# A change to a kernel

A Trainium2 kernel in raw Bass. Each change is traced through the code before it is run; then its result is given, and at the end why.

## The inputs

From the reference program:

~~~python
kernel_name = 'mk_metaformer_d2_conv_nhwc256_r4_c0e1d2'
~~~

The reference program's inputs, by name, type and shape:

~~~text
x: float32 [32, 16, 16, 64]
L0_conv_w1: float32 [3, 3, 64, 64]
L0_conv_b1: float32 [64]
L0_conv_w2: float32 [3, 3, 64, 64]
L0_conv_b2: float32 [64]
L0_ffn_router_w: float32 [8, 64]
L0_ffn_w1: float32 [8, 64, 64]
L0_ffn_b1: float32 [8, 64]
L0_ffn_w2: float32 [8, 64, 64]
L0_ffn_b2: float32 [8, 64]
L1_conv_Wd: float32 [8, 64, 64]
L1_conv_Wc: float32 [64, 512]
L1_conv_bc: float32 [64]
L1_ffn_Wr: float32 [64, 8]
L1_ffn_br: float32 [8]
L1_ffn_W1: float32 [8, 64, 64]
L1_ffn_b1: float32 [8, 64]
L1_ffn_g1: float32 [8, 64]
L1_ffn_be1: float32 [8, 64]
L1_ffn_m1: float32 [8, 64]
L1_ffn_v1: float32 [8, 64]
L1_ffn_W2: float32 [8, 64, 64]
L1_ffn_b2: float32 [8, 64]
L1_ffn_g2: float32 [8, 64]
L1_ffn_be2: float32 [8, 64]
L1_ffn_m2: float32 [8, 64]
L1_ffn_v2: float32 [8, 64]
L1_ffn_Wo: float32 [8, 64, 64]
L1_ffn_bo: float32 [8, 64]
~~~

## The kernel

This version passes the check below. Parts that the changes do not touch are left out, as marked.

~~~python
from contextlib import ExitStack
import concourse.bass as bass
from concourse import mybir
ALU = mybir.AluOpType
ACT = mybir.ActivationFunctionType
AX = mybir.AxisListType
F32 = mybir.dt.float32
F32R = mybir.dt.float32r
P = 128
B, H, W, C = 32, 16, 16, 64
E = 8
T = 4
NP = B // 2
KP = E // 2
CH = P * T
NB = NP // 2
T2 = 2 * T
# ... lines 18 to 21 left out
LAG = 4
NM = NB + LAG
# ... lines 24 to 26 left out
VECS = ["L0_ffn_b1", "L1_ffn_b1", "L1_ffn_g1", "L1_ffn_be1", "L1_ffn_m1", "L1_ffn_v1",
# ... lines 28 to 34 left out
def wait(eng, sem, value):
    if isinstance(value, int) and value <= 0:
        return
    eng.wait_ge(sem, value)
def rep(ap, axis, n):
    shape = list(ap.shape)
    shape[axis] = n
    return ap.broadcast_to(shape)
def metaformer_kernel(nc, a, out):
    ctx = ExitStack()
    with ctx:
        def sb(name, shape, dt=F32):
            return ctx.enter_context(nc.sbuf_tensor(name, shape, dt))
        sems = {}
# ... lines 49 to 59 stand in the diff
        two_ident = sb("two_ident", [P, C])
        half_mean = sb("half_mean", [P, P])
        sel_f = sb("sel_f", [P, KP, P])
        sel = sb("sel", [P, KP, P], F32R)
# ... lines 64 to 72 left out
        w1f = sb("w1f", [P, E * C])
        w1s = sb("w1s", [P, 2, E * C], F32R)
# ... lines 75 to 79 left out
        wdT = sb("wdT", [C, 8, 2, C])
# ... lines 81 to 95 stand in the diff
        veps = sb("veps", [P, 16])
# ... lines 97 to 107 left out
        YZ = sb("YZ", [P, NP, 2, C])
# ... lines 109 to 122 left out
        cs = sb("cs", [P, T2 * P], F32R)
# ... lines 124 to 129 stand in the diff
        one2 = sb("one2", [P, T2, E])
# ... lines 131 to 136 left out
        xcn = Zd[:, 0:NP // 2, :].rearrange("p i (u c) -> p (i u) c", c=C)
        xnc = YZ[:, :, :, :].rearrange("p (v i) t c -> p v (i t) c", v=2)
        hlc = xn[:, :, :].bitcast(F32R).rearrange("p (v i) (t s c) -> p v (i t) s c", v=2, t=2, s=2)
        fsum = sb("fsum", [P, T2, C])
        feat = Td[:, 8:10, :].rearrange("p i (u c) -> p (i u) c", u=2)
        featT = Td[0:C, 0:4, :].rearrange("p i n -> p (i n)")
        fl = sb("fl", [P, 4, T, E])
# ... lines 144 to 150 stand in the diff
        S = sem
        x_in = [S(f"x_in{g}") for g in range(NG)]
        x_first = [S(f"x_first{half}") for half in range(2)]
# ... lines 154 to 159 stand in the diff
        conv_wT, conv_wTs, conv_v, conv_vs = S("conv_wT"), S("conv_wTs"), S("conv_v"), S("conv_vs")
# ... lines 161 to 233 left out
        mix_centred = S("mix_centred")
# ... lines 235 to 241 stand in the diff
        conv_copied = S("conv_copied")
        mix_back_done = S("mix_back_done")
        mix_added = S("mix_added")
        ffn_T = S("ffn_T")
        ffn_T_copied = S("ffn_T_copied")
        batch_sum = S("batch_sum")
        rt_tensor = S("rt_tensor")
        rt_logits = S("rt_logits")
        rt_vector = S("rt_vector")
        rt_scalar = S("rt_scalar")
        rt_exp_table = S("rt_exp_table")
        rt_spread = S("rt_spread")
        rt_copied_vector = S("rt_copied_vector")
        rt_copied_scalar = S("rt_copied_scalar")
        const_added = S("const_added")
        layer1_done = S("layer1_done")
        layer1_relu = S("layer1_relu")
        layer2_done = S("layer2_done")
        layer2_scaled = S("layer2_scaled")
        layer3_done = S("layer3_done")
        ffn_y_copied = S("ffn_y_copied")
        ffn_y_back = S("ffn_y_back")
        ffn_added = S("ffn_added")
        stored = S("stored")
        x_dram = a["x"].rearrange("b h w c -> (b h w c)").rearrange("(i p n) -> p i n", p=P, n=T * C)
        o_dram = out.rearrange("b h w c -> (b h w c)").rearrange("(i p n) -> p i n", p=P, n=T * C)
        def blk(t, b):
            return t[:, bass.ds(2 * b, 2), :].rearrange("p i (t c) -> p (i t) c", c=C)
        def slots(g):
            return slice(0 if g < NB else T2, T2 if g < LAG else 2 * T2)
# ... lines 272 to 282 left out
        def halves(j):
            return slice(C * j, C * (j + 1))
# ... lines 285 to 288 left out
        def _(sp):
            for half in range(2):
                first = slice(GP // 2 * half, GP // 2 * (half + 1))
                sp.dma_start(x[:, first, :], x_dram[:, first, :]).then_inc(x_first[half], 16)
            for g in range(1, NG):
# ... lines 294 to 300 stand in the diff
            for half in range(2):
                s = slice(C * half, C * (half + 1))
                sp.dma_start(vec_rows[ROW_GB1:ROW_GB1 + 1, s], a["L0_conv_b1"].rearrange("(a c) -> a c", a=1)).then_inc(w_vec, 16)
                sp.dma_start(vec_rows[ROW_GB2:ROW_GB2 + 1, s], a["L0_conv_b2"].rearrange("(a c) -> a c", a=1)).then_inc(w_vec, 16)
                sp.dma_start(vec_rows[ROW_ROUTER:NROWS, s], a["L0_ffn_router_w"]).then_inc(w_vec, 16)
            sp.dma_start(vec_rows[ROW_BC:ROW_BC + 1, 0:C], a["L1_conv_bc"].rearrange("(a c) -> a c", a=1)).then_inc(w_vec, 16)
            for half in range(2):
                s = slice(C * half, C * (half + 1))
                sp.dma_start(w1f[s, :].rearrange("p (e h) -> p e h", e=E), a["L0_ffn_w1"].rearrange("e c h -> c e h")).then_inc(w_moe, 16)
                sp.dma_start(b2rows[E * half:E * (half + 1), :], a["L0_ffn_b2"]).then_inc(w_moe, 16)
                sp.dma_start(w2[s, :, :], a["L0_ffn_w2"].rearrange("(k two) h c -> two h k c", two=2)[half]).then_inc(w_moe, 16)
                sp.dma_start(wd[s, :, :], a["L1_conv_Wd"].rearrange("(k two) c e -> two c k e", two=2)[half]).then_inc(w_conv, 16)
            sp.dma_start(wc[:, :, :], a["L1_conv_Wc"].rearrange("o (d e) -> o d e", d=8)).then_inc(w_conv, 16)
# ... lines 314 to 331 stand in the diff
            g.memset(neg_half[:, :], -0.5).then_inc(consts, 1)
            g.memset(pos_half[:, :], 0.5).then_inc(consts, 1)
            g.memset(eps_vec[:, 0:T2], EPS_C).then_inc(consts, 1)
# ... lines 335 to 341 stand in the diff
            g.memset(half_mean[:, :], 0.0).then_inc(consts, 1)
# ... lines 343 to 354 left out
            fill(ident[:, :], 1.0, 0, [[-1, P]]).then_inc(consts, 1)
# ... lines 356 to 361 left out
            for base in (0, -E):
# ... lines 363 to 369 stand in the diff
                g.tensor_scalar(veps[:, :], mv2[:, gr % 2, :, 1], EPS_C, None, ALU.add).then_inc(tok_var_eps, 1)
# ... lines 371 to 402 left out
            for i, (n, bn) in enumerate((("1", bn1), ("2", bn2))):
                pool.wait_ge(bn_pow, i + 1)
                k = 2 + 4 * i
                g.tensor_tensor(bn[:, 0, :], bn_t[:, 2 * i + 1, :], col("L1_ffn_g" + n), ALU.mult).then_inc(bn_step, 1)
                g.tensor_tensor(bn_t[:, 2 * i, :], col("L1_ffn_b" + n), col("L1_ffn_m" + n), ALU.subtract).then_inc(bn_step, 1)
                pool.wait_ge(bn_step, k + 2)
                g.tensor_tensor(bn_t[:, 2 * i + 1, :], bn_t[:, 2 * i, :], bn[:, 0, :], ALU.mult).then_inc(bn_step, 1)
                pool.wait_ge(bn_step, k + 3)
                g.tensor_tensor(bn[:, 1, :], bn_t[:, 2 * i + 1, :], col("L1_ffn_be" + n), ALU.add).then_inc(bn_step, 1)
# ... lines 412 to 419 stand in the diff
# ... lines 420 to 422 left out
                gx = blk(xn, b).rearrange("p (i t) c -> p i t c", t=T)
                gb = rep(gate[:, 2 * b:2 * b + 2, :].rearrange("p i (o c) -> p i o c", o=1), 2, T)
                g.tensor_tensor(gx, gx, gb, ALU.mult).then_inc(gated, 1)
                pool.wait_ge(gated, b)
                g.tensor_tensor(blk(x, b), blk(x, b), blk(xn, b), ALU.add).then_inc(x1_ready, 1)
# ... lines 428 to 473 left out
            def mix_rstd(g_):
                sl = slots(g_)
# ... lines 476 to 479 left out
                g.tensor_tensor(veps[:, sl], mv[:, sl, 1], eps_vec[:, sl], ALU.add).then_inc(mix_var_eps, 1)
                pool.wait_ge(mix_var_eps, g_ + 1)
# ... lines 482 to 488 stand in the diff
# ... lines 489 to 491 left out
# ... lines 492 to 498 stand in the diff
                    pool.wait_ge(mix_normed, g_)
                    g.tensor_tensor(fsum[:, :, :], fsum[:, :, :], xnc[:, (g_ - 1) % 2, T2:2 * T2], ALU.add).then_inc(batch_sum, 1)
            pool.wait_ge(rt_vector, R_CTAB)
            ct = rep(ctab[:, :].rearrange("p (o n) -> p o n", o=1), 1, 2)
            with g.Fori(0, NB) as b:
                g.tensor_tensor(x[:, bass.ds(2 * b, 2), :], x[:, bass.ds(2 * b, 2), :], ct, ALU.add).then_inc(const_added, 1)
        @block.vector
        def _(dve):
            v = nc.vector
            def over(col, n, c=C):
                return rep(col.rearrange("p (n o) -> p n o", o=1), 2, c)
# ... lines 510 to 679 left out
            def mix_stat(g_, part):
                b, s0 = (g_ - LAG, T2) if part else (g_, 0)
# ... lines 682 to 686 left out
                if part:
                    dve.wait_ge(mix_added, 2 * b + 2)
# ... lines 689 to 695 stand in the diff
# ... lines 696 to 707 left out
            def mix_sub(g_):
# ... lines 709 to 722 stand in the diff
                i = 2 * b + q
                dve.wait_ge(mix_back_done, i + 1)
                v.tensor_tensor(x[:, i, :], x[:, i, :], bank[4 + q][:, 0:T * C], ALU.add).then_inc(mix_added, 1)
# ... lines 726 to 813 left out
            for half in range(2):
                flat = b2sel[halves(half), :, :, :].rearrange("p k s e -> p (k s e)")
                step = 2 * E + 2
# ... lines 817 to 822 stand in the diff
            v.tensor_tensor(gx, gx, gb, ALU.mult).then_inc(first_x1, 1)
            dve.wait_ge(first_x1, 1)
            v.tensor_tensor(blk(x, 0), blk(x, 0), blk(xn, 0), ALU.add).then_inc(first_x1, 1)
# ... lines 826 to 829 left out
# ... lines 830 to 836 stand in the diff
# ... lines 837 to 898 left out
            for b in range(NM - 2):
# ... lines 900 to 904 left out
                if b + 3 < NM:
                    mix_aggr(b + 3)
# ... lines 907 to 917 stand in the diff
            rstep(R_FEATT, v.tensor_copy(featT[:, :], bank[1][0:C, :]))
            dve.wait_ge(rt_logits, 1)
            brb = rep(br[:, :].rearrange("p (o e) -> p o e", o=1), 1, T)
            rstep(R_LOG, v.tensor_tensor(fl[:, 0], bank[0][:, 0:T * E].rearrange("p (t e) -> p t e", t=T), brb, ALU.add))
            dve.wait_ge(rt_vector, R_LOG)
            rstep(R_MAX, v.tensor_reduce(fm[:, 0, :], fl[:, 0], AX.X, ALU.max))
            dve.wait_ge(rt_vector, R_MAX)
# ... lines 925 to 927 left out
            dve.wait_ge(rt_vector, R_SUM)
            rstep(R_REC, v.reciprocal(fm[:, 2, :], fm[:, 1, :]))
            dve.wait_ge(rt_vector, R_REC)
            rstep(R_W, v.tensor_tensor(fl[:, 3], fl[:, 2], over(fm[:, 2, :], T, E), ALU.mult))
            dve.wait_ge(rt_vector, R_W)
# ... lines 933 to 973 stand in the diff
            def z_diagonals(gr):
                act_e.wait_ge(Z0_ready, gr + 1)
                act_e.wait_ge(diag_zero, 1)
                for j in range(2):
                    last = s.activation(on_diag(Zd, gr, j), YZ[halves(j), GP * gr:GP * (gr + 1), 1, :], ACT.Copy)
# ... lines 979 to 1031 left out
            act_e.wait_ge(cols_ready, 1)
# ... lines 1033 to 1040 stand in the diff
            act_e.wait_ge(conv_wT, 1)
            s.activation(wdT[:, :, 0, :], bank[6][0:C, :].rearrange("p (d c) -> p d c", d=8), ACT.Copy).then_inc(conv_wTs, 1)
            ns_copy(7)
            gate_relu(0)
            s.activation(wdT[:, :, 1, :], bank[6][0:C, :].rearrange("p (d c) -> p d c", d=8), ACT.Copy).then_inc(conv_wTs, 1)
            gate_tanh(0)
            ns_copy(8)
            s.activation(wcT[:, :, :].rearrange("p d c -> p (d c)"), bank[7][0:C, :], ACT.Copy).then_inc(conv_wTs, 1)
# ... lines 1049 to 1063 left out
            def evac_c(b, q):
# ... lines 1065 to 1067 left out
                s.activation(cs[:, CH * q:CH * (q + 1)], bank[6 + q][:, :], ACT.Copy).then_inc(weights_T_copied, 1)
            def evac_y(b, q):
                act_e.wait_ge(second_done, KP * (2 * b + q + 1))
                wait(act_e, moe_y_back, 2 * b + q - 1)
                s.activation(yTs[:, q, :], bank[4 + q][:, 0:2 * P], ACT.Copy).then_inc(moe_y_copied, 1)
            def gelu(b, n):
                N = 8 * b + n
                act_e.wait_ge(hidden_done, N + 1)
# ... lines 1076 to 1087 stand in the diff
                act_e.wait_ge(mix_T, i + 1)
                wait(act_e, conv_done, i - 1)
                src = bank[6 + q][:, :].rearrange("p (t i r w) -> p i r w t", t=T, i=2, r=H)
                for j in range(2):
                    dst = xp[:, 2 * q + j, 1:H + 1, 1:W + 1].rearrange("p r (w t) -> p r w t", t=T)
                    last = s.activation(dst, src[:, j], ACT.Copy)
                last.then_inc(mix_padded, 1)
            def mix_bias(b, q):
                i = 2 * b + q
# ... lines 1097 to 1105 stand in the diff
# ... lines 1106 to 1144 left out
            for b in range(NM - 1):
                if b + 1 < NB:
                    mix_pad(b + 1, 0)
                if 0 <= b < NB:
# ... lines 1149 to 1195 stand in the diff
            def rows_out(gr):
# ... lines 1197 to 1360 left out
            def moe_second(b, n):
# ... lines 1362 to 1369 left out
                for half in range(2):
                    last = t.matmul(bank[4 + q][C * half:C * (half + 1), 0:2 * P], w2[:, k, :],
                                    scaled[:, n % 2, 2 * P * half:2 * P * (half + 1)], start=False, stop=(k == KP - 1))
                last.then_inc(second_done, 1)
            def back(yt, s_yT, s_yo, b, q):
                pe.wait_ge(s_yT, 2 * b + q + 1)
                o = bank[4 + q][:, 2 * P:4 * P].rearrange("p (h j c) -> p j h c", h=2, j=2)
# ... lines 1377 to 1395 stand in the diff
                wait(pe, conv_copied, i - 1)
                for d, (dx, dy) in enumerate(DIRECTIONS):
                    src = xp[:, 2 * q:2 * q + 2, 1 - dy:1 - dy + H, 1 - dx:1 - dx + W]
                    last = t.matmul(bank[q][:, :], vconv[:, d, :, :].rearrange("p s c -> p (s c)"), src,
                                    start=(d == 0), stop=(d == 7))
                last.then_inc(conv_done, 1)
            def mix_back(b, q):
# ... lines 1403 to 1407 left out
                for j in range(T):
# ... lines 1409 to 1426 stand in the diff
            for b in range(NB):
                more = b + 1 < NB
                for n in range(8):
# ... lines 1430 to 1441 left out
                    if n == 3 and b:
# ... lines 1443 to 1450 stand in the diff
                back(yTs, moe_y_copied, moe_y_back, b, 0)
            moe_second(NB - 1, 6)
            moe_second(NB - 1, 7)
            back(yTs, moe_y_copied, moe_y_back, NB - 1, 1)
            pe.wait_ge(hidden_gelu, 8 * NB)
            pe.wait_ge(hidden_scaled, 8 * NB)
            for b in range(NM - 3):
# ... lines 1458 to 1472 stand in the diff
                    for k in range(KP):
# ... lines 1474 to 1571 stand in the diff
        'L1_ffn_be2', 'L1_ffn_m2', 'L1_ffn_v2', 'L1_ffn_Wo', 'L1_ffn_bo']
# ... lines 1573 to 1592 left out
~~~

## The check

Each version is built for the chip and then run in the instruction-level simulator with its race detector on. The run must end, and the outputs must be finite and agree with the reference within bounds. A version can fail by a data race, a semaphore race, a deadlock, NaN or inf, wrong values, a read of memory that it has not written, or a refusal by the build. The simulator fills memory that was never written with NaN and refuses most reads of bytes that still belong to an earlier tile. The race detector takes semaphore waits and drains, with what follows from them, as order. Queue order serves between TensorE's matmuls and transposes, except in the row-tile case below; on another engine it does not order a compute instruction's write after an earlier compute instruction's read, whatever the distance. It also counts as data races, when nothing orders them, two engines on one PSUM bank and 32-partition quadrant, reads included; two matmuls from different row tiles of one tiling mode into one bank and quadrant; and two Pool instructions in which different Q7 cores both read or both write the same 16 partitions, the cores being counted from each operand's start partition. A wait on an engine's compute instruction covers its earlier compute instructions. Most reads of SBUF or PSUM bytes last written under another tensor's name are refused, padding included.

## Change 1, to the kernel above

~~~diff
--- before.py
+++ after.py
@@ -49,11 +49,12 @@
         def sem(name):
             sems[name] = ctx.enter_context(nc.semaphore(name))
             return sems[name]
-        bank = [ctx.enter_context(nc.psum_tensor(f"bank{i}", [P, 512], F32)) for i in range(8)]
+        pair = [ctx.enter_context(nc.psum_tensor(f"pair{i}", [P, 2, 512], F32)) for i in range(4)]
+        bank = [pair[i // 2][:, i % 2, :] for i in range(8)]
         x = sb("x", [P, NP, T * C])
         xn = sb("xn", [P, NP, T * C])
         gate = sb("gate", [P, NP, C])
-        xs_ffn = sb("xs_ffn", [P, NB, T2 * P], F32R)
+        xs_ffn = sb("xs_ffn", [P, NB, CH])
         ident = sb("ident", [P, P])
         two_ident15 = sb("two_ident15", [P, C])
         same_img = sb("same_img", [P, P])
@@ -81,15 +82,16 @@
         wcT = sb("wcT", [C, 8, C])
         vconv = sb("vconv", [P, 8, 2, C], F32R)
         f1f = sb("f1f", [P, E * C])
-        f1s = sb("f1s", [P, 2, E * C], F32R)
-        f2 = sb("f2", [P, KP, P])
+        f2 = sb("f2", [P, KP, C])
         fo = sb("fo", [P, KP, C])
+        fo2 = sb("fo2", [P, E, C])
         bo = sb("bo", [2 * E, C])
         wr = sb("wr", [C, E])
         br = sb("br", [P, E])
         bn1 = sb("bn1", [P, 2, KP])
         bn2 = sb("bn2", [P, 3, KP])
         bn_t = sb("bn_t", [P, 4, KP])
+        neg_shift2 = sb("neg_shift2", [P, KP, 2])
         stats = sb("stats", [P, 16, 6])
         mv2 = sb("mv", [P, 2, 16, 2])
         mv = mv2[:, 0]
@@ -124,6 +126,9 @@
         act = sb("act", [P, 2, CH])
         scaled = sb("scaled", [P, 2, CH])
         yTs = sb("yTs", [P, 2, 2 * P])
+        hid1 = sb("hid1", [P, 2, 2, CH])
+        hid2 = sb("hid2", [P, 2, 2, CH])
+        yTf = sb("yTf", [P, 2, 2 * P])
         lg = sb("lg", [P, T2, E])
         tmp = sb("tmp", [P, T2, E])
         one1 = sb("one1", [P, T2, E])
@@ -144,7 +149,7 @@
         fm = sb("fm", [P, 4, T])
         whl = sb("whl", [P, T, 2, E], F32R)
         wT = sb("wT", [2 * E, T * P], F32R)
-        wspread = YZ[:, :, :, :].rearrange("p (k i) t c -> p k (i t c)", k=KP)
+        wspread = YZ[:, :, :, :].rearrange("p (k i) t c -> p k (i t c)", k=KP).rearrange("p k (u t n) -> p k u t n", u=2, t=T)
         b2sel = sb("b2sel", [P, KP, 2, E])
         u16 = sb("u16", [2 * E, C])
         ctab = sb("ctab", [P, T * C])
@@ -154,6 +159,7 @@
         w_gate, w_moe, w_conv, w_ffn, w_vec = S("w_gate"), S("w_moe"), S("w_conv"), S("w_ffn"), S("w_vec")
         consts, consts_v, zeroed = S("consts"), S("consts_v"), S("zeroed")
         vecs_ready, cols_ready = S("vecs_ready"), S("cols_ready")
+        neg_shift_dup = S("neg_shift_dup")
         w_hi, w_lo, f2_scaled, b2_sel, diag_zero = (S(n) for n in ("w_hi", "w_lo", "f2_scaled", "b2_sel", "diag_zero"))
         own_zero = S("own_zero")
         bn_step, bn_pow, s2_spread = S("bn_step"), S("bn_pow"), S("s2_spread")
@@ -235,7 +241,6 @@
         mix_normed = S("mix_normed")
         mix_high_ready = S("mix_high_ready")
         mix_low_ready = S("mix_low_ready")
-        mix_low_last = S("mix_low_last")
         mix_T = S("mix_T")
         mix_padded = S("mix_padded")
         conv_done = S("conv_done")
@@ -294,7 +299,7 @@
                 sp.dma_start(x[:, GP * g:GP * (g + 1), :], x_dram[:, GP * g:GP * (g + 1), :]).then_inc(x_in[g], 16)
             sp.dma_start(gw1[:, :], a["L0_conv_w1"][1, 1]).then_inc(w_gate, 16)
             sp.dma_start(gw2[:, :], a["L0_conv_w2"][1, 1]).then_inc(w_gate, 16)
-            sp.wait_ge(zeroed, 3)
+            sp.wait_ge(zeroed, 2)
             for name in VECS:
                 sp.dma_start(vec_rows[ROW[name]:ROW[name] + KP, :],
                              a[name].rearrange("(k two) h -> k (two h)", two=2)).then_inc(w_vec, 16)
@@ -314,18 +319,27 @@
             for half in range(2):
                 s = slice(C * half, C * (half + 1))
                 sp.dma_start(f1f[s, :].rearrange("p (e h) -> p e h", e=E), a["L1_ffn_W1"].rearrange("e c h -> c e h")).then_inc(w_ffn, 16)
-                sp.dma_start(f2[s, :, s], a["L1_ffn_W2"].rearrange("(k two) h o -> two h k o", two=2)[half]).then_inc(w_ffn, 16)
+                sp.dma_start(f2[s, :, :], a["L1_ffn_W2"].rearrange("(k two) h o -> two h k o", two=2)[half]).then_inc(w_ffn, 16)
                 sp.dma_start(fo[s, :, :], a["L1_ffn_Wo"].rearrange("(k two) h c -> two h k c", two=2)[half]).then_inc(w_ffn, 16)
+                sp.dma_start(fo2[s, :, :], a["L1_ffn_Wo"].rearrange("e h c -> h e c")).then_inc(w_ffn, 16)
             for part in range(2):
                 sp.dma_start(bo[E * part:E * (part + 1), :], a["L1_ffn_bo"]).then_inc(w_ffn, 16)
             sp.dma_start(wr[:, :], a["L1_ffn_Wr"]).then_inc(w_ffn, 16)
             sp.dma_start(br[:, :], rep(a["L1_ffn_br"].rearrange("(a e) -> a e", a=1), 0, P)).then_inc(w_ffn, 16)
-            with sp.Fori(0, NP) as i:
-                sp.wait_ge(ffn_added, i + 1)
-                sp.dma_start(o_dram[:, bass.ds(i, 1), :], x[:, bass.ds(i, 1), :]).then_inc(stored, 16)
-            sp.wait_ge(stored, 16 * NP)
-        R_FEAT, R_FEATT, R_LOG, R_MAX, R_SUB, R_SUM, R_REC, R_W, R_WH, R_WL, R_U16, R_CTAB = range(1, 13)
-        W_GATE, W_VEC, W_MOE, W_CONV, W_FFN = 32, 16 * (len(VECS) + 7), 96, 48, 16 * 10
+            for b in range(NB):
+                sp.wait_ge(ffn_added, b + 1)
+                sp.dma_start(o_dram[:, 2 * b:2 * b + 2, :], x[:, 2 * b:2 * b + 2, :]).then_inc(stored, 16)
+            sp.wait_ge(stored, 16 * NB)
+        R_U16, R_FEAT, R_FEATT, R_LOG, R_MAX, R_SUB, R_SUM, R_REC, R_W, R_WH, R_WL, R_CTAB = range(1, 13)
+        W_GATE, W_VEC, W_MOE, W_CONV, W_FFN = 32, 16 * (len(VECS) + 7), 96, 48, 16 * 12
+        def pair_of(product, n):
+            if product == "layer1":
+                at = 2 * n - 1 + max(0, (n - 3) // 4) if n else 0
+            elif product == "layer2":
+                at = 2 * n + 2 + max(0, (n - 2) // 4)
+            else:
+                at = 9 * n + 13
+            return pair[(3, 1, 0)[at % 3]]
         @block.gpsimd
         def _(pool):
             g = nc.gpsimd
@@ -335,7 +349,6 @@
             g.memset(eps_vec[:, T2:2 * T2], EPS_T).then_inc(consts, 1)
             g.memset(vec_rows[:, :], 0.0).then_inc(zeroed, 1)
             g.memset(b2rows[:, :], 0.0).then_inc(zeroed, 1)
-            g.memset(f2[:, :, :], 0.0).then_inc(zeroed, 1)
             g.memset(ident[:, :], 0.0).then_inc(consts, 1)
             g.memset(two_ident15[:, :], 0.0).then_inc(consts, 1)
             g.memset(two_ident[:, :], 0.0).then_inc(consts, 1)
@@ -363,7 +376,7 @@
                 pool.wait_ge(consts, n)
                 fill(sel_f[:, :, :].rearrange("p k (u h) -> p k u h", u=2), 1.0, base, [[-2, KP], [-1, 2], [0, C]]).then_inc(consts, 1)
                 n += 1
-            pool.wait_ge(zeroed, 3)
+            pool.wait_ge(zeroed, 2)
             def tok_rstd(gr):
                 pool.wait_ge(tok_mean_var, gr + 1)
                 wait(pool, tok_rstd_ready, gr)
@@ -412,8 +425,7 @@
             pool.wait_ge(bn_step, 10)
             g.tensor_scalar(bn2[:, 2, :], bn2[:, 1, :], -1.0, None, ALU.mult).then_inc(bn_step, 1)
             for i, (lo, src, high) in enumerate(((router[:, 1, :], cols[:, ROW_ROUTER:NROWS], router[:, 0, :]),
-                                                 (w1s[:, 1, :], w1f[:, :], w1s[:, 0, :]),
-                                                 (f1s[:, 1, :], f1f[:, :], f1s[:, 0, :]))):
+                                                 (w1s[:, 1, :], w1f[:, :], w1s[:, 0, :]))):
                 pool.wait_ge(w_hi, i + 1)
                 g.tensor_tensor(lo, src, high.bitcast(F32), ALU.subtract).then_inc(w_lo, 1)
             def moe_x1(b):
@@ -482,7 +494,7 @@
                 wait(pool, mix_normed, g_ - 1)
                 g.tensor_tensor(rstdc[:, g_ % 2, sl], veps[:, sl], neg_half[:, sl], ALU.pow).then_inc(mix_rstd_ready, 1)
             def mix_low(g_):
-                sl = slots(g_)
+                sl = slice(0, T2)
                 pool.wait_ge(mix_high_ready, g_ + 1)
                 g.tensor_tensor(hlc[:, g_ % 2, sl, 1, :], xnc[:, g_ % 2, sl], hlc[:, g_ % 2, sl, 0, :].bitcast(F32),
                                 ALU.subtract).then_inc(mix_low_ready, 1)
@@ -492,7 +504,7 @@
             for g_ in range(2, NM + 1):
                 if g_ < NM:
                     mix_rstd(g_)
-                if g_ - 1 < NM - 1:
+                if g_ - 1 < NB:
                     mix_low(g_ - 1)
                 if LAG <= g_ - 1 < NM - 2:
                     wait(pool, batch_sum, g_ - 1 - LAG)
@@ -689,7 +701,8 @@
                 else:
                     dve.wait_ge(moe_added, 2 * b + 2)
                 for t in range(T2):
-                    last = v.bn_stats(stats[:, s0 + t, :], blk(x, b)[:, t, :])
+                    at = 2 * (t % T) + t // T if part else t
+                    last = v.bn_stats(stats[:, s0 + at, :], blk(x, b)[:, t, :])
                 last.then_inc(mix_slot_stats, 1)
             def mix_aggr(g_):
                 dve.wait_ge(mix_slot_stats, min(g_ + 1, NB) + max(g_ + 1 - LAG, 0))
@@ -709,14 +722,20 @@
                 dve.wait_ge(mix_mean_var, g_ + 1)
                 wait(dve, mix_normed, g_)
                 for b, s0 in mix_parts(g_):
-                    last = v.tensor_tensor(xcn[:, s0:s0 + T2], blk(x, b), over(mv[:, s0:s0 + T2, 0], T2), ALU.subtract)
+                    if s0:
+                        xb = blk(x, b).rearrange("p (i t) c -> p t i c", t=T)
+                        mean = rep(mv[:, s0:s0 + T2, 0].rearrange("p (t i o) -> p t i o", t=T, o=1), 3, C)
+                        last = v.tensor_tensor(xcn[:, s0:s0 + T2].rearrange("p (t i) c -> p t i c", t=T), xb, mean, ALU.subtract)
+                    else:
+                        last = v.tensor_tensor(xcn[:, 0:T2], blk(x, b), over(mv[:, 0:T2, 0], T2), ALU.subtract)
                 last.then_inc(mix_centred, 1)
             def mix_mult(g_):
                 sl = slots(g_)
                 dve.wait_ge(mix_centred, g_ + 1)
                 dve.wait_ge(mix_rstd_ready, g_ + 1)
-                wait(dve, mix_low_ready, g_ - 1)
-                wait(dve, mix_high_ready, g_ - 1)
+                wait(dve, mix_low_ready, min(g_ - 1, NB))
+                wait(dve, mix_high_ready, min(g_ - 1, NB))
+                wait(dve, ffn_T, g_ - 1 - LAG)
                 wait(dve, batch_sum, g_ - 1 - LAG)
                 v.tensor_tensor(xnc[:, g_ % 2, sl], xcn[:, sl], over(rstdc[:, g_ % 2, sl], sl.stop - sl.start), ALU.mult).then_inc(mix_normed, 1)
             def mix_add(b, q):
@@ -817,6 +836,9 @@
                 for part in range(2):
                     first = E * part + half
                     v.tensor_copy(flat[:, first:first + (KP - 1) * step + 1:step], bn2[halves(half), 1, :]).then_inc(b2_sel, 1)
+            for half in range(2):
+                for two in range(2):
+                    v.tensor_copy(neg_shift2[halves(half), :, two], bn2[halves(two), 2, :]).then_inc(neg_shift_dup, 1)
             dve.wait_ge(gate_ready, 1)
             gx = blk(xn, 0).rearrange("p (i t) c -> p i t c", t=T)
             gb = rep(gate[:, 0:2, :].rearrange("p i (o c) -> p i o c", o=1), 2, T)
@@ -830,7 +852,9 @@
             row_sums(3)
             dve.wait_ge(s2_spread, 1)
             dve.wait_ge(w_ffn, W_FFN)
-            v.tensor_tensor(f2[:, :, :], f2[:, :, :], bank[6][:, :].rearrange("p (k n) -> p k n", n=P), ALU.mult).then_inc(f2_scaled, 1)
+            for j in range(2):
+                s2 = bank[6][halves(j), :].rearrange("p (k n) -> p k n", n=P)[:, :, halves(j)]
+                v.tensor_tensor(f2[halves(j), :, :], f2[halves(j), :, :], s2, ALU.mult).then_inc(f2_scaled, 1)
             dve.wait_ge(conv_vs, 1)
             v8 = bank[7][:, :].rearrange("p (d o) -> p d o", d=8)
             v.tensor_tensor(vconv[:, :, 1, :], v8, vconv[:, :, 0, :].bitcast(F32), ALU.subtract).then_inc(conv_vs, 1)
@@ -907,11 +931,10 @@
                 mix_mult(b + 2)
                 if b + 3 < NM:
                     mix_sub(b + 3)
-            dve.wait_ge(mix_high_ready, NM)
-            sl, u = slots(NM - 1), (NM - 1) % 2
-            v.tensor_tensor(hlc[:, u, sl, 1, :], xnc[:, u, sl], hlc[:, u, sl, 0, :].bitcast(F32), ALU.subtract).then_inc(mix_low_last, 1)
             def rstep(n, ins):
                 ins.then_inc(rt_vector, 1)
+            dve.wait_ge(rt_tensor, 1)
+            rstep(R_U16, v.tensor_tensor(u16[:, :], bank[4][0:2 * E, 0:C], bo[:, :], ALU.add))
             dve.wait_ge(rt_tensor, 2)
             rstep(R_FEAT, v.tensor_copy(feat[:, :, :].rearrange("p t c -> p (t c)"), bank[0][:, 0:T * C]))
             dve.wait_ge(rt_tensor, 3)
@@ -933,41 +956,38 @@
             rstep(R_WH, v.tensor_copy(whl[:, :, 0, :], fl[:, 3]))
             dve.wait_ge(rt_vector, R_WH)
             rstep(R_WL, v.tensor_tensor(whl[:, :, 1, :], fl[:, 3], whl[:, :, 0, :].bitcast(F32), ALU.subtract))
-            rstep(R_U16, v.tensor_tensor(u16[:, :], bank[4][0:2 * E, 0:C], bo[:, :], ALU.add))
-            dve.wait_ge(rt_spread, 1)
-            v.tensor_copy(wspread[:, 0, :], bank[0][:, :]).then_inc(rt_copied_vector, 1)
-            def ffn_scale(b, n):
+            def spread_in(k):
+                dve.wait_ge(rt_spread, k + 1)
+                v.tensor_copy(wspread[:, k].rearrange("p u t n -> p (u t n)"), bank[4][:, :]).then_inc(rt_copied_vector, 1)
+            def ffn_scale(n):
                 k = n % KP
-                dve.wait_ge(layer2_done, 8 * b + n + 1)
-                wait(dve, layer3_done, 8 * b + n - 1)
-                v.scalar_tensor_tensor(out=scaled[:, n % 2, :], in0=bank[2 + n % 2][:, :], scalar=bn2[:, 2, k:k + 1],
-                                       in1=wspread[:, k, :], op0=ALU.max, op1=ALU.mult).then_inc(layer2_scaled, 1)
-            def ffn_add(b, q):
-                dve.wait_ge(ffn_y_back, 2 * b + q + 1)
+                dve.wait_ge(layer2_done, n + 1)
+                wait(dve, layer3_done, n - 1)
+                if k % 2:
+                    dve.wait_ge(rt_copied_scalar, k // 2 + 1)
+                else:
+                    dve.wait_ge(rt_copied_vector, k // 2 + 1)
+                for u in range(2):
+                    h = pair_of("layer2", n)[:, u, :].rearrange("p (j n) -> p j n", j=2)
+                    w = rep(wspread[:, k, u].rearrange("p (o t) n -> p o (t n)", o=1), 1, 2)
+                    v.scalar_tensor_tensor(out=hid2[:, n % 2, u, :].rearrange("p (j n) -> p j n", j=2), in0=h,
+                                           scalar=neg_shift2[:, k, u:u + 1], in1=w, op0=ALU.max, op1=ALU.mult).then_inc(layer2_scaled, 1)
+            def ffn_add(b):
+                dve.wait_ge(ffn_y_back, b + 1)
                 dve.wait_ge(const_added, b + 1)
-                xi = x[:, bass.ds(2 * b + q, 1), :].rearrange("p o n -> p (o n)")
-                v.tensor_tensor(xi, xi, bank[4 + q][:, 2 * P:4 * P], ALU.add).then_inc(ffn_added, 1)
-            dve.wait_ge(rt_copied_vector, 1)
-            ffn_scale(0, 0)
-            dve.wait_ge(rt_copied_scalar, 1)
-            ffn_scale(0, 1)
-            dve.wait_ge(rt_spread, 3)
-            v.tensor_copy(wspread[:, 2, :], bank[0][:, :]).then_inc(rt_copied_vector, 1)
+                xb = x[:, 2 * b:2 * b + 2, :].rearrange("p i n -> p (i n)")
+                v.tensor_tensor(xb, xb, pair_of("back", b)[:, 0, :], ALU.add).then_inc(ffn_added, 1)
+            spread_in(0)
+            dve.wait_ge(neg_shift_dup, 4)
+            ffn_scale(0)
+            spread_in(2)
             dve.wait_ge(rt_tensor, 5)
-            rstep(R_CTAB, v.tensor_copy(ctab[:, :], bank[5][:, 0:T * C]))
-            dve.wait_ge(rt_copied_vector, 2)
-            ffn_scale(0, 2)
-            dve.wait_ge(rt_copied_scalar, 2)
-            for n in range(3, 8):
-                ffn_scale(0, n)
-            ffn_add(0, 0)
-            with v.Fori(1, NB) as b:
-                for n in range(8):
-                    ffn_scale(b, n)
-                    if n == 3:
-                        ffn_add(b + -1, 1)
-                ffn_add(b, 0)
-            ffn_add(NB - 1, 1)
+            rstep(R_CTAB, v.tensor_copy(ctab[:, :], bank[4][:, 0:T * C]))
+            for n in range(1, KP * NB):
+                ffn_scale(n)
+                if n > KP and n % KP == 1:
+                    ffn_add(n // KP - 1)
+            ffn_add(NB - 1)
         @block.scalar
         def _(act_e):
             s = nc.scalar
@@ -1033,8 +1053,6 @@
             s.activation(router[:, 0, :], cols[:, ROW_ROUTER:NROWS], ACT.Copy).then_inc(w_hi, 1)
             act_e.wait_ge(w_moe, W_MOE)
             s.activation(w1s[:, 0, :], w1f[:, :], ACT.Copy).then_inc(w_hi, 1)
-            act_e.wait_ge(w_ffn, W_FFN)
-            s.activation(f1s[:, 0, :], f1f[:, :], ACT.Copy).then_inc(w_hi, 1)
             act_e.wait_ge(consts, 30)
             s.activation(sel[:, :, :], sel_f[:, :, :], ACT.Copy).then_inc(w_hi, 1)
             ns_copy(6)
@@ -1076,12 +1094,11 @@
                 wait(act_e, hidden_scaled, N - 1)
                 s.activation(act[:, n % 2, :], bank[n % 2][:, :], ACT.Gelu, bias=cols[:, n % KP:n % KP + 1]).then_inc(hidden_gelu, 1)
             def mix_high(g_):
-                sl = slots(g_)
+                sl = slice(0, T2)
                 act_e.wait_ge(mix_normed, g_ + 1)
                 if g_ == 0:
                     act_e.wait_ge(x1_ready, NB - 1)
                 wait(act_e, mix_T, 2 * min(g_ - 1, NB))
-                wait(act_e, ffn_T, 2 * (g_ - 1 - LAG))
                 s.activation(hlc[:, g_ % 2, sl, 0, :], xnc[:, g_ % 2, sl], ACT.Copy).then_inc(mix_high_ready, 1)
             def mix_pad(b, q):
                 i = 2 * b + q
@@ -1097,9 +1114,9 @@
                 act_e.wait_ge(conv_done, i + 1)
                 wait(act_e, mix_back_done, i - 1)
                 s.activation(cvs[:, q, :], bank[q][:, :], ACT.Identity, bias=cols[:, ROW_BC:ROW_BC + 1]).then_inc(conv_copied, 1)
-            def ffn_in(b, q):
-                act_e.wait_ge(ffn_T, 2 * b + q + 1)
-                s.activation(xs_ffn[:, b, CH * q:CH * (q + 1)], bank[2 + q][:, :], ACT.Copy).then_inc(ffn_T_copied, 1)
+            def ffn_in(b):
+                act_e.wait_ge(ffn_T, b + 1)
+                s.activation(xs_ffn[:, b, :], bank[2 + b % 2][:, :], ACT.Copy).then_inc(ffn_T_copied, 1)
             act_e.wait_ge(conv_v, 1)
             s.activation(vconv[:, :, 0, :], bank[7][:, :].rearrange("p (d o) -> p d o", d=8), ACT.Copy).then_inc(conv_vs, 1)
             hi(0, 0, moe_normed, moe_high, [])
@@ -1149,47 +1166,39 @@
                     mix_bias(b, 0)
                 if 0 <= b < NB:
                     mix_bias(b, 1)
-                if b + 2 < NM:
+                if b + 2 < NB:
                     mix_high(b + 2)
                 if b + 1 < NB:
                     mix_pad(b + 1, 1)
                 if b + 2 == NM - 1:
                     s.activation(fm[:, 3, :], neg_half[:, 0:T], ACT.Exp).then_inc(rt_exp_table, 1)
                 if b + 1 >= LAG:
-                    ffn_in(b + 1 - LAG, 0)
-                    ffn_in(b + 1 - LAG, 1)
-            def evac_f(b, q):
-                act_e.wait_ge(layer3_done, KP * (2 * b + q + 1))
-                wait(act_e, ffn_y_back, 2 * b + q - 1)
-                s.activation(yTs[:, q, :], bank[4 + q][:, 0:2 * P], ACT.Copy).then_inc(ffn_y_copied, 1)
-            def first_relu(b, n):
+                    ffn_in(b + 1 - LAG)
+            def first_relu(n):
                 k = n % KP
-                act_e.wait_ge(layer1_done, 8 * b + n + 1)
-                wait(act_e, layer2_done, 8 * b + n - 1)
-                s.activation(act[:, n % 2, :], bank[6 + n % 2][:, :], ACT.Relu, scale=bn1[:, 0, k:k + 1],
+                act_e.wait_ge(layer1_done, n + 1)
+                wait(act_e, layer2_done, n - 1)
+                s.activation(hid1[:, n % 2, :, :], pair_of("layer1", n)[:, :, :], ACT.Relu, scale=bn1[:, 0, k:k + 1],
                              bias=bn1[:, 1, k:k + 1]).then_inc(layer1_relu, 1)
+            def evac_f(b):
+                act_e.wait_ge(layer3_done, KP * (b + 1))
+                wait(act_e, ffn_y_back, b)
+                s.activation(yTf[:, :, :], pair[2][:, :, 0:2 * P], ACT.Copy).then_inc(ffn_y_copied, 1)
             act_e.wait_ge(bn_step, 11)
-            first_relu(0, 0)
+            first_relu(0)
             act_e.wait_ge(rt_vector, R_SUB)
             s.activation(fl[:, 2], fl[:, 1], ACT.Exp).then_inc(rt_scalar, 1)
-            first_relu(0, 1)
+            first_relu(1)
             act_e.wait_ge(rt_tensor, 4)
             s.activation(wT[:, :], bank[1][0:2 * E, :], ACT.Copy).then_inc(rt_scalar, 1)
             for i in range(2):
                 act_e.wait_ge(rt_spread, 2 * i + 2)
-                s.activation(wspread[:, 2 * i + 1, :], bank[1][:, :], ACT.Copy).then_inc(rt_copied_scalar, 1)
-            for n in range(2, 8):
-                first_relu(0, n)
-                if n == 6:
-                    evac_f(0, 0)
-            with s.Fori(1, NB) as b:
-                for n in range(8):
-                    first_relu(b, n)
-                    if n == 2:
-                        evac_f(b + -1, 1)
-                    if n == 6:
-                        evac_f(b, 0)
-            evac_f(NB - 1, 1)
+                s.activation(wspread[:, 2 * i + 1].rearrange("p u t n -> p (u t n)"), bank[5][:, :], ACT.Copy).then_inc(rt_copied_scalar, 1)
+            for n in range(2, KP * NB):
+                first_relu(n)
+                if n > KP and n % KP == 1:
+                    evac_f(n // KP - 1)
+            evac_f(NB - 1)
         @block.tensor
         def _(pe):
             t = nc.tensor
@@ -1377,19 +1386,21 @@
                 for j in range(2):
                     last = t.transpose(o[:, j], yt[:, q, P * j:P * (j + 1)], ident[:, :])
                 last.then_inc(s_yo, 1)
-            def mix_x(g_, part, q):
-                if g_ == NM - 1:
-                    pe.wait_ge(mix_low_last, 1)
-                else:
-                    pe.wait_ge(mix_low_ready, g_ + 1)
-                if part == 0:
-                    wait(pe, mix_padded, 2 * g_ + q - 1)
-                else:
-                    wait(pe, ffn_T_copied, 2 * (g_ - LAG) + q - 1)
+            def mix_x(g_, q):
+                pe.wait_ge(mix_low_ready, g_ + 1)
+                wait(pe, mix_padded, 2 * g_ + q - 1)
                 for j in range(T):
-                    last = t.transpose(bank[(2 if part else 6) + q][:, P * j:P * (j + 1)],
-                                       hlc[:, g_ % 2, T2 * part + T * q + j, :, :].rearrange("p s c -> p (s c)").bitcast(F32), ident[:, :])
-                last.then_inc(ffn_T if part else mix_T, 1)
+                    last = t.transpose(bank[6 + q][:, P * j:P * (j + 1)],
+                                       hlc[:, g_ % 2, T * q + j, :, :].rearrange("p s c -> p (s c)").bitcast(F32), ident[:, :])
+                last.then_inc(mix_T, 1)
+            def ffn_x(g_):
+                b = g_ - LAG
+                pe.wait_ge(mix_normed, g_ + 1)
+                wait(pe, ffn_T_copied, b - 1)
+                o = bank[2 + b % 2].rearrange("p (j t n) -> p t j n", j=2, t=T)
+                for j in range(T):
+                    last = t.transpose(o[:, j], xnc[:, g_ % 2, T2 + 2 * j:T2 + 2 * j + 2, :].rearrange("p i c -> p (i c)"), ident[:, :])
+                last.then_inc(ffn_T, 1)
             def mix_conv(b, q):
                 i = 2 * b + q
                 pe.wait_ge(mix_padded, i + 1)
@@ -1409,18 +1420,18 @@
                     last = t.matmul(bank[4 + q][:, C * j:C * (j + 1)], cvs[:, q, j:CH:T], two_ident[:, :], start=True, stop=True)
                 last.then_inc(mix_back_done, 1)
             gate_conv1(1)
-            pe.wait_ge(f2_scaled, 1)
+            pe.wait_ge(f2_scaled, 2)
             moe_x(0, 0)
             pe.wait_ge(conv_vs, 2)
             moe_x(0, 1)
             gate_conv2(1)
-            pe.wait_ge(w_lo, 3)
+            pe.wait_ge(w_lo, 2)
             moe_logits(0, 0)
             moe_logits(0, 1)
             gate_spread(1)
             pe.wait_ge(gate_ready, 2)
             pe.wait_ge(conv2_tanh, 2)
-            pe.wait_ge(w_hi, 4)
+            pe.wait_ge(w_hi, 3)
             pe.wait_ge(ns_YZ_copied, 2 * STEPS)
             moe_c(0, 0)
             moe_c(0, 1)
@@ -1443,8 +1454,8 @@
                         back(yTs, moe_y_copied, moe_y_back, b - 1, 1)
                     if n == 7 and not more:
                         pe.wait_ge(weights_T_copied, 2 * NB)
-                        mix_x(0, 0, 0)
-                        mix_x(0, 0, 1)
+                        mix_x(0, 0)
+                        mix_x(0, 1)
                 if more:
                     moe_c(b + 1, 0)
                     moe_c(b + 1, 1)
@@ -1458,15 +1469,14 @@
                 if 0 <= b < NB:
                     mix_conv(b, 0)
                 if b + 1 < NB:
-                    mix_x(b + 1, 0, 0)
-                    mix_x(b + 1, 0, 1)
+                    mix_x(b + 1, 0)
+                    mix_x(b + 1, 1)
                 if 0 <= b < NB:
                     mix_conv(b, 1)
                     mix_back(b, 0)
                     mix_back(b, 1)
                 if b + 1 >= LAG:
-                    mix_x(b + 1, 1, 0)
-                    mix_x(b + 1, 1, 1)
+                    ffn_x(b + 1)
                 if b == NB:
                     pe.wait_ge(b2_sel, 4)
                     pe.wait_ge(mix_added, 2 * NB)
@@ -1474,98 +1484,114 @@
                         last = t.matmul(bank[4][0:2 * E, 0:C], b2sel[:, k, :, :].rearrange("p s e -> p (s e)"), fo[:, k, :],
                                         start=(k == 0), stop=(k == KP - 1))
                     last.then_inc(rt_tensor, 1)
-            def ffn1(b, n):
-                q, k = n // KP, n % KP
-                wait(pe, layer1_relu, 8 * b + n - 1)
-                if n == 0:
-                    pe.wait_ge(ffn_T_copied, 2 * b + 2)
-                src = xs_ffn[:, bass.ds(b, 1), CH * q:CH * (q + 1)].rearrange("p o n -> p (o n)")
-                for part in range(2):
-                    last = t.matmul(bank[6 + n % 2][:, :], f1s[:, part, P * k:P * (k + 1)], src,
-                                    start=(part == 0), stop=(part == 1))
+            def ffn1(n):
+                b, k = n // KP, n % KP
+                if k == 0:
+                    pe.wait_ge(ffn_T_copied, b + 1)
+                if n > KP and k == 0:
+                    pe.wait_ge(ffn_added, b - 1)
+                elif n > KP and k == 3:
+                    pe.wait_ge(layer1_relu, n)
+                else:
+                    wait(pe, layer2_scaled, 2 * (n - 2))
+                for r in range(2):
+                    for u in range(2):
+                        e = 2 * k + u
+                        last = t.matmul(pair_of("layer1", n)[halves(u), r, :], f1f[halves(r), C * e:C * (e + 1)], xs_ffn[halves(r), b, :],
+                                        start=True, stop=True)
                 last.then_inc(layer1_done, 1)
-            def ffn2(b, n):
+            def ffn2(n):
                 k = n % KP
-                pe.wait_ge(layer1_relu, 8 * b + n + 1)
-                wait(pe, layer2_scaled, 8 * b + n - 1)
-                t.matmul(bank[2 + n % 2][:, :], f2[:, k, :], act[:, n % 2, :], start=True, stop=True).then_inc(layer2_done, 1)
-            def ffn3(b, n):
-                q, k = (n // KP) % 2, n % KP
+                pe.wait_ge(layer1_relu, n + 1)
+                if n > KP and k == 2:
+                    pe.wait_ge(layer2_scaled, 2 * n)
+                for u in range(2):
+                    for r in range(2):
+                        last = t.matmul(pair_of("layer2", n)[halves(r), u, :], f2[halves(u), k, :], hid1[halves(u), n % 2, r, :],
+                                        start=True, stop=True)
+                last.then_inc(layer2_done, 1)
+            def ffn3(n):
+                b, k = n // KP, n % KP
                 if k == 0:
-                    wait(pe, ffn_y_copied, 2 * b + q - 1)
-                    wait(pe, ffn_added, 2 * b + q - 1)
-                pe.wait_ge(layer2_scaled, 8 * b + n + 1)
-                for half in range(2):
-                    last = t.matmul(bank[4 + q][C * half:C * (half + 1), 0:2 * P], fo[:, k, :],
-                                    scaled[:, n % 2, 2 * P * half:2 * P * (half + 1)], start=(k == 0), stop=(k == KP - 1))
+                    wait(pe, ffn_y_copied, b)
+                pe.wait_ge(layer2_scaled, 2 * n + 2)
+                for u in range(2):
+                    for r in range(2):
+                        for half in range(2):
+                            last = t.matmul(pair[2][halves(half), r, 0:2 * P], fo2[halves(r), 2 * k + u, :],
+                                            hid2[halves(r), n % 2, u, :].rearrange("p (j h u n) -> p h u j n", j=2, h=2, u=2)[:, half],
+                                            start=(k == 0 and u == 0), stop=(k == KP - 1 and u == 1))
                 last.then_inc(layer3_done, 1)
+            def ffn_back(b):
+                pe.wait_ge(ffn_y_copied, b + 1)
+                pe.wait_ge(layer2_scaled, 2 * min(KP * b + KP + 1, KP * NB))
+                o = pair_of("back", b)[:, 0, :].rearrange("p (r h j c) -> p r j h c", r=2, h=2, j=2)
+                for r in range(2):
+                    for j in range(2):
+                        last = t.transpose(o[:, r, j], yTf[:, r, P * j:P * (j + 1)], ident[:, :])
+                last.then_inc(ffn_y_back, 1)
             pe.wait_ge(conv_copied, 2 * NB)
             pe.wait_ge(mix_padded, 2 * NB)
             pe.wait_ge(batch_sum, NB - 2)
             for q in range(2):
-                t.matmul(bank[0][:, 0:T * C], half_mean[:, :], fsum[:, T * q:T * (q + 1), :].rearrange("p t c -> p (t c)"),
+                t.matmul(bank[0][:, 0:T * C], half_mean[:, :], fsum[:, q:T2:2, :],
                          start=(q == 0), stop=False)
             for g_ in (NM - 2, NM - 1):
                 pe.wait_ge(mix_normed, g_ + 1)
                 for q in range(2):
-                    s0 = T2 + T * q
+                    s0 = T2 + q
                     last = t.matmul(bank[0][:, 0:T * C], half_mean[:, :],
-                                    xnc[:, g_ % 2, s0:s0 + T, :].rearrange("p t c -> p (t c)"),
+                                    xnc[:, g_ % 2, s0:2 * T2:2, :],
                                     start=False, stop=(g_ == NM - 1 and q == 1))
             last.then_inc(rt_tensor, 1)
-            mix_x(NM - 2, 1, 0)
-            mix_x(NM - 2, 1, 1)
+            ffn_x(NM - 2)
             pe.wait_ge(rt_vector, R_FEAT)
             for j in range(T):
                 last = t.transpose(bank[1][0:C, P * j:P * (j + 1)], feat[:, j, :], ident[:, :])
             last.then_inc(rt_tensor, 1)
-            mix_x(NM - 1, 1, 0)
-            mix_x(NM - 1, 1, 1)
-            ffn1(0, 0)
+            ffn_x(NM - 1)
+            ffn1(0)
             pe.wait_ge(rt_vector, R_FEATT)
             for j in range(T):
                 last = t.matmul(bank[0][:, E * j:E * (j + 1)], featT[:, P * j:P * (j + 1)], wr[:, :], start=True, stop=True)
             last.then_inc(rt_logits, 1)
-            ffn1(0, 1)
-            pe.wait_ge(ffn_T_copied, 2 * NB)
-            pe.wait_ge(f2_scaled, 1)
-            ffn2(0, 0)
+            pe.wait_ge(ffn_T_copied, NB)
+            ffn1(1)
             pe.wait_ge(rt_vector, R_WL)
             for j in range(T):
                 last = t.transpose(bank[1][0:2 * E, P * j:P * (j + 1)], whl[:, j, :, :].rearrange("p s e -> p (s e)").bitcast(F32), ident[:, :])
             last.then_inc(rt_tensor, 1)
-            ffn2(0, 1)
+            def weights_out(k):
+                for u in range(2):
+                    one = rep(sel[0:2 * E, k, C * u:C * u + 1], 1, P)
+                    last = t.matmul(bank[4 + k % 2][:, 2 * P * u:2 * P * (u + 1)], one, wT[:, :].rearrange("p (t n) -> p t n", t=T)[:, :, 0:C],
+                                    start=True, stop=True)
+                last.then_inc(rt_spread, 1)
             pe.wait_ge(rt_scalar, 2)
-            for k in range(KP):
-                if k == 2:
-                    pe.wait_ge(rt_vector, R_U16)
-                    for j in range(T):
-                        last = t.matmul(bank[5][:, C * j:C * (j + 1)], wT[:, P * j:P * (j + 1)].bitcast(F32), u16[:, :], start=True, stop=True)
-                    last.then_inc(rt_tensor, 1)
-                    pe.wait_ge(rt_copied_vector, 1)
-                if k == 3:
-                    pe.wait_ge(rt_copied_scalar, 1)
-                t.matmul(bank[k % 2][:, :], sel[0:2 * E, k, :], wT[:, :], start=True, stop=True).then_inc(rt_spread, 1)
-            for n in range(2, 8):
-                ffn1(0, n)
-                if n >= 3:
-                    ffn2(0, n - 1)
-                if n - 2 == KP:
+            weights_out(0)
+            weights_out(1)
+            pe.wait_ge(f2_scaled, 2)
+            ffn2(0)
+            pe.wait_ge(rt_copied_vector, 1)
+            weights_out(2)
+            pe.wait_ge(rt_copied_scalar, 1)
+            weights_out(3)
+            pe.wait_ge(rt_copied_vector, 2)
+            for j in range(T):
+                last = t.matmul(bank[4][:, C * j:C * (j + 1)], wT[:, P * j:P * (j + 1)].bitcast(F32), u16[:, :], start=True, stop=True)
+            last.then_inc(rt_tensor, 1)
+            for n in range(1, KP * NB):
+                if n + 1 < KP * NB:
+                    ffn1(n + 1)
+                ffn2(n)
+                if n > KP and n % KP == 1:
+                    ffn_back(n // KP - 1)
+                if n == 1:
                     pe.wait_ge(rt_vector, R_CTAB)
-                ffn3(0, n - 2)
-            back(yTs, ffn_y_copied, ffn_y_back, 0, 0)
-            with t.Fori(1, NB) as b:
-                for n in range(8):
-                    ffn1(b, n)
-                    ffn2(b, n - 1)
-                    ffn3(b, n - 2)
-                    if n == 3:
-                        back(yTs, ffn_y_copied, ffn_y_back, b + -1, 1)
-                back(yTs, ffn_y_copied, ffn_y_back, b, 0)
-            ffn2(NB, -1)
-            ffn3(NB, -2)
-            ffn3(NB, -1)
-            back(yTs, ffn_y_copied, ffn_y_back, NB - 1, 1)
+                    pe.wait_ge(rt_copied_scalar, 2)
+                ffn3(n - 1)
+            ffn3(KP * NB - 1)
+            ffn_back(NB - 1)
 _INS = ['x', 'L0_conv_w1', 'L0_conv_b1', 'L0_conv_w2', 'L0_conv_b2', 'L0_ffn_router_w', 'L0_ffn_w1', 'L0_ffn_b1',
         'L0_ffn_w2', 'L0_ffn_b2', 'L1_conv_Wd', 'L1_conv_Wc', 'L1_conv_bc', 'L1_ffn_Wr', 'L1_ffn_br', 'L1_ffn_W1',
         'L1_ffn_b1', 'L1_ffn_g1', 'L1_ffn_be1', 'L1_ffn_m1', 'L1_ffn_v1', 'L1_ffn_W2', 'L1_ffn_b2', 'L1_ffn_g2',
~~~

### Trace

1. Hunks in order.
- PSUM becomes four `pair` tensors, and `bank[i]` a view of them. `xs_ffn` is halved. `f1s` goes, `f2` narrows. `fo2`, `neg_shift2`, `hid1`, `hid2`, `yTf` are new.
- `wspread` becomes k,u,t,n. `neg_shift_dup` is added, `mix_low_last` removed.
- SP: `zeroed` 3 to 2, `fo2` loads, `W_FFN` 16*12, stores per b. The `R_` numbers are reordered; `pair_of` is new.
- Pool: the `f2` memset and the `f1s` low part go; `mix_low` covers slots 0..7 only.
- DVE: layer-1 slots become t-major. `mix_mult` waits on `ffn_T`. `neg_shift2` copies, `f2` scaling in two halves, the router tail and `ffn_scale`/`ffn_add` are new.
- ACT: `f1s` goes; `mix_high`, `ffn_in`, `first_relu`, `evac_f` change.
- PE: `mix_x`, `ffn_x`, `ffn1`/`2`/`3`, `ffn_back`, `weights_out`; waits on `f2_scaled`, `w_lo`, `w_hi` change.

2. Space per partition: `xs_ffn` gives back 16 KiB, `f1s` 4 KiB, `f2` 1 KiB. `hid1`+`hid2` take 16 KiB, `fo2` 2 KiB, `yTf` 2 KiB, `neg_shift2` 32 B. The net is about 1 KiB smaller.

3. Constants. SP issues per half `f1f`, `f2`, `fo`, `fo2` (8), then `bo` twice, `wr`, `br`: 12, matching `W_FFN`. Two memsets raise `zeroed`, matching 2. `w_hi` gets router, w1s, sel = 3; `w_lo` gets 2. DVE waits `W_FFN` before scaling `f2`, and PE waits `f2_scaled` 2, so `f1f`, `fo2`, `wr` are ordered for PE. Every byte of the narrower `f2` is loaded, so the lost memset leaves no hole.

4. Does `xnc` survive until PE reads it directly? `mix_mult(g_)` overwrites the buffer of g_-2. `ffn_x(g_-2)` is the (g_-1-LAG)th increment of `ffn_T`, exactly the new wait. For g_=11 that is 6, meaning `ffn_x(9)`. The fsum read is covered by `batch_sum` 6, and mix reads by `min(g_ - 1, NB)` = 8, the total of high and low increments. `wspread` overlays `xnc`; its first write needs `rt_spread` 1, from PE after both last `ffn_x` calls.

5. Slot order. `at = 2 * (t % T) + t // T` puts image i, token t at 2t+i, as in `mix_sub`. `fsum[:, q:T2:2, :]` thus gathers the four tokens of image q. `ffn_x` transposes slots 2j, 2j+1, so partitions are (i c) and columns (j t n), as `xs_ffn[halves(r), b, :]` needs.

6. Row tiles. `ffn1` writes `pair_of(...)[halves(u), r, :]` from rows `halves(r)`; `ffn2` writes bank u from rows `halves(u)`; `ffn3` writes bank r from rows `halves(r)`. The bank index always equals the row tile, so no bank receives two row tiles of this mode. `ffn3` starts once per bank and column half (k=0,u=0). The Trainium skill's PSUM page clears bits per bank and written quadrants, so the halves do not disturb each other.

7. Does the rotation of pairs 3,1,0 meet its waits? Positions: L1(0)=0, L1(1)=1, L2(0)=2, L1(2)=3, L2(1)=4, L1(3)=5, L2(2)=6, L1(4)=7, ..., L1(6)=11, L2(5)=12, back(0)=13, L1(7)=14, L2(6)=15, L1(8)=16. Each reuses the pair three earlier.
- L1(2) after L1(0): `ffn2(0)` already waited relu 1.
- L1(3) after L2(0): `layer2_scaled` 2. L1(4) after L2(1): 4.
- L2(5) after L1(5): relu 6.
- back(0) after L2(4): scaled 10.
- L1(7) after L1(6): relu 7. L2(6) after L2(5): scaled 12.
- L1(8) after back(0): `ffn_added` 1. L1(9)=18 after L2(6): scaled 14.
- Last: back(7)=76 follows back(6)=67 on pair 1. It waits scaled 64, and DVE issues `ffn_add(6)` before `ffn_scale(30)`, so that wait covers it.

8. First entry: pair 3 after `mix_padded` 2*NB; pair 1 after `ffn_T_copied` NB; pair 0 after R_WL and `rt_scalar` 2, which cover the readers of banks 0 and 1. Banks 4 and 5 after `mix_added` 2*NB.

9. Router tail. `rt_tensor` counts b2sel, features, featT, whl, ctab as 1..5, matching the DVE and ACT waits; R_U16=1 through R_CTAB=12 match program order. Bank 4: `weights_out(2)` waits `rt_copied_vector` 1, ctab waits 2, `ffn3(0)` waits R_CTAB. Bank 5: `weights_out(3)` waits `rt_copied_scalar` 1, `ffn3(0)` waits 2. `sel` column C*u selects expert 2k+u in both high and low rows. Taking 64 of 128 tokens is right if the image halves share one mean, as `half_mean` and the single feature sum indicate; its fill is left out.

10. Deadlock? ACT stops at `rt_spread` 4 before `first_relu(2)`. PE reaches `weights_out(3)` needing only `spread_in(0)` and ACT's first copy; `ffn2(0)` needs relu 1, already issued. Steady trip n=5: `ffn_back(0)` needs `evac_f(0)`, which needs `layer3_done` 4 (PE trip 4) and relu(5). It also needs scaled 10, from `ffn_scale(4)`, which needs `layer3_done` 3. All come earlier. `ffn1(8)` needs `ffn_add(0)`, issued after `ffn_scale(5)`. No cycle.

11. Double buffers. `hid1[n%2]`: relu waits `layer2_done` n-1. `hid2[n%2]`: scale waits `layer3_done` n-1. `yTf`: `evac_f(b)` waits `ffn_y_back` b. `ffn3(4b)` waits `ffn_y_copied` b. All exact.

12. Layout out. `ffn3` columns per half are (u j n) with token 2*half+u; `ffn_back` places block j at (r h j c), token 2h+j. This equals x's (i t c). `wspread` (t n) repeated over j fits layer 2's (j t n). The 3-D DVE and moving operands stay within three free dimensions, and only one DVE input is PSUM.

13. `neg_shift2` reads `bn2[:, 2, :]`, Pool's 11th `bn_step`. Is DVE ordered after it? The preceding copies read `bn2[:, 1, :]`, the 10th. The DVE wait lies in omitted lines, so 10 or 11 cannot be told. If 10, B follows; nothing printed shows it. The values and partitions are right: half `two` goes to both halves.

14. Pool keeps `mix_low` to g_=7 and its fsum branch still waits `mix_normed`. `mix_high` writes only 0..7. SP stores after `ffn_added` b+1, and `ffn_add` waits `const_added`.

15. Every printed count closes. The riskiest new access is pair reuse by `ffn_back`, whose own write is closed by `pe.wait_ge(layer2_scaled, 2 * min(KP * b + KP + 1, KP * NB))`. The open doubt is the unseen `bn_step` wait, a possible race. The forecast is a pass.

Verdict before the run: it passes the check (chance of passing: 76 in 100).

### Result

The version passed the check. It also gave the right result on a Trainium2 chip.

## Why change 1 passed

A near version failed with a data race:

~~~text
PsumBankConflict: PSUM bank conflict (core 0): PE WRITE(pair0) and the earlier Activation READ(pair0) both use PSUM bank 0, partitions 0-31, and nothing orders them: the earlier instruction is Activation instruction #266 and engine PE is only synchronized with Activation instructions through #265.
Prior Instruction I-3031 : ACT Activation wait:S[layer2_done]>=5 out=[dt.float32@hid1_set:[[2048, 128], [1, 1024]]] in=[dt.float32@pair0_set:[[1024, 128], [1, 1024]], dt.float32@bn1_set+6:[[8, 128], [1, 1]], dt.float32@bn1_set+2:[[8, 128], [1, 1]], 0] func=ActivationFunctionType.Relu  update:S[layer1_relu]++1
[cut]
~~~

From that version to this one:

~~~diff
--- before.py
+++ after.py
@@ -1489,7 +1489,10 @@
                 if k == 0:
                     pe.wait_ge(ffn_T_copied, b + 1)
-                wait(pe, layer2_scaled, 2 * (n - 2))
-                if n > KP and n % KP == 3:
-                    pe.wait_ge(ffn_added, n // KP - 1)
+                if n > KP and k == 0:
+                    pe.wait_ge(ffn_added, b - 1)
+                elif n > KP and k == 3:
+                    pe.wait_ge(layer1_relu, n)
+                else:
+                    wait(pe, layer2_scaled, 2 * (n - 2))
                 for r in range(2):
                     for u in range(2):
@@ -1501,6 +1504,6 @@
                 k = n % KP
                 pe.wait_ge(layer1_relu, n + 1)
-                if n > KP and n % KP == 3:
-                    pe.wait_ge(ffn_added, n // KP - 1)
+                if n > KP and k == 2:
+                    pe.wait_ge(layer2_scaled, 2 * n)
                 for u in range(2):
                     for r in range(2):
@@ -1522,5 +1525,5 @@
             def ffn_back(b):
                 pe.wait_ge(ffn_y_copied, b + 1)
-                wait(pe, layer2_scaled, 2 * (KP * b + KP + 1))
+                pe.wait_ge(layer2_scaled, 2 * min(KP * b + KP + 1, KP * NB))
                 o = pair_of("back", b)[:, 0, :].rearrange("p (r h j c) -> p r j h c", r=2, h=2, j=2)
                 for r in range(2):
~~~

The easiest place to break is the reuse of three PSUM pairs by three products. `pair_of` puts layer 1 of n=6 at position 11 and of n=7 at 14; both give `pair0`, with no product between them there. So `ffn1(7)` may write only after `first_relu(6)` has read. The line that holds this is `elif n > KP and k == 3:` with `pe.wait_ge(layer1_relu, n)`, a wait for 7.

The near version shows what it prevents. Its Prior Instruction I-3031 is a Relu waiting `layer2_done` >= 5, which is n=6, reading `pair0`. The PE writer is not named; it is likely `ffn1(7)`, whose waits there were `layer2_scaled` 10 and `ffn_added` 0. Ten scalings prove only products through n=4. The last ACT instruction known to PE, #265, is likely `evac_f(0)`, waited by `ffn_back(0)`; #266 is the next relu.

By the same count, the near `ffn1(8)` lacked `ffn_added` 1 before rewriting the pair of `back(0)`, position 13 against 16 (not run). The new `k == 0` branch supplies it.

The deciding rule is in the message and the Trainium skill's PSUM page: two engines on one bank and quadrant need an order, reads included.

The trace in hindsight. Step 7 decided it: it checked the main reuses three positions back and named "L1(7) after L1(6): relu 7", the very pair behind the near version's message. The recounted positions agree: 11 and 14 on pair 0, 13 and 16 on pair 1, 67 and 76 on pair 1. Step 13 rested on a left-out `bn_step` wait before the `neg_shift2` copies; the pass settles that no race was reported there. Step 9 inferred the equal image halves because the fill of `half_mean` is left out; the correct outputs settle that too.

To carry over. When several products rotate through shared PSUM pairs, write out the position of each product and check that each write waits for the reader of the product last held by that pair, including the trips where an extra product shifts the rotation.
